# A change to a kernel

A Trainium2 kernel in Tile. Each change is traced through the code before it is run; then its result is given, and at the end why.

## The inputs

From the reference program:

~~~python
kernel_name = 'mk_adaln_attn_ffn_d1_seqx_r4_589c89'
~~~

The reference program's inputs, by name, type and shape:

~~~text
x: float32 [8, 512, 256]
fside_16xSxS_0: float32 [16, 512, 512]
cond_64: float32 [8, 64]
mask_BxS_bk0: bool [8, 512]
L0_cond_g_in: float32 [256]
L0_cond_null_attn_bias: float32 [16]
L0_cond_Wq: float32 [256, 1024]
L0_cond_Wkv: float32 [256, 128]
L0_cond_Wo: float32 [1024, 256]
L0_cond_g_out: float32 [256]
L0_attn_Wq: float32 [256, 256]
L0_attn_bq: float32 [256]
L0_attn_Wdown: float32 [256, 64]
L0_attn_bdown: float32 [64]
L0_attn_Wup: float32 [64, 512]
L0_attn_bup: float32 [512]
L0_attn_Wout: float32 [256, 256]
L0_attn_bout: float32 [256]
L0_cond2_wt: float32 [8, 256]
L0_cond2_wg: float32 [8, 64]
L0_cond2_w_gate: float32 [8, 256, 128]
L0_cond2_w_up: float32 [8, 256, 128]
L0_cond2_w_down: float32 [8, 128, 256]
L0_cond2_sw_gate: float32 [256, 256]
L0_cond2_sw_up: float32 [256, 256]
L0_cond2_sw_down: float32 [256, 256]
L0_ffn_in_proj_w: float32 [768, 256]
L0_ffn_in_proj_b: float32 [768]
L0_ffn_out_proj_w: float32 [256, 256]
L0_ffn_out_proj_b: float32 [256]
L0_ffn_ln1_g: float32 [256]
L0_ffn_ln1_b: float32 [256]
L0_ffn_ln2_g: float32 [256]
L0_ffn_ln2_b: float32 [256]
L0_ffn_w_group: float32 [256, 4]
L0_ffn_b_group: float32 [4]
L0_ffn_w_expert: float32 [4, 256, 2]
L0_ffn_b_expert: float32 [4, 2]
L0_ffn_w1: float32 [8, 256, 512]
L0_ffn_b1: float32 [8, 512]
L0_ffn_w2: float32 [8, 512, 256]
L0_ffn_b2: float32 [8, 256]
~~~

## The kernel

This version passes the check below. Parts that the changes do not touch are left out, as marked.

~~~python
from contextlib import ExitStack
from itertools import chain
import concourse.bass as bass
import concourse.tile as tile
from concourse import mybir
from concourse.masks import make_identity
from concourse._compat import with_exitstack
F32 = mybir.dt.float32
U8 = mybir.dt.uint8
AF = mybir.ActivationFunctionType
ALU = mybir.AluOpType
AX = mybir.AxisListType
PSUM = bass.MemoryType.PSUM
P = 128
B, S, D = 8, 512, 256
NT = S // P
KD = D // P
H = 16
DH = 64
HD = 16
E = 8
F = 512
EPS = 1e-5
MASKED = -1.0e30
@with_exitstack
def tile_adaln_attn_ffn(ctx: ExitStack, tc: tile.TileContext, a: dict, out: bass.AP):
    nc = tc.nc
    def bc(ap, axis, n):
        v = ap.unsqueeze(axis)
        shape = list(v.shape)
        shape[axis] = n
        return v.to_broadcast(shape)
    def copy(k, dst, src):
        if k % 2:
            nc.scalar.copy(dst, src)
        else:
            nc.vector.tensor_copy(dst, src)
    def weave(main, side, n):
        for _ in main:
            for _ in range(n):
                next(side, None)
        for _ in side:
            pass
    keep = ctx.enter_context(tc.tile_pool(name="keep", bufs=1))
    ident = keep.tile([P, P], F32, name="ident", tag="ident")
    make_identity(nc, ident)
    cst = keep.tile([P, 270], F32, name="cst", tag="cst")
# ... lines 48 to 51 left out
    rank8, rank4, rank2 = cst[:, 256:264], cst[:, 264:268], cst[:, 268:270]
    mhalf = keep.tile([P, 4], F32, name="mhalf", tag="mhalf")
    nc.vector.memset(mhalf, -0.5)
    x1 = [keep.tile([P, NT, D], F32, name=f"x1_{b}", tag=f"x1_{b}") for b in range(B)]
    def ln_stats(pool, srcs):
        n = len(srcs)
        mv = pool.tile([P, n, 2], F32, name="ln_mv", tag="ln_mv", bufs=3)
        for t, s in enumerate(srcs):
            st = pool.tile([P, 6], F32, name="ln_st", tag="ln_st", bufs=3)
            nc.vector.bn_stats(st, s)
            nc.vector.bn_aggr(mv[:, t, :], st)
        ve = pool.tile([P, n], F32, name="ln_ve", tag="ln_ve", bufs=3)
        nc.vector.tensor_scalar(ve, mv[:, :, 1], EPS, None, ALU.add)
        rs = pool.tile([P, n], F32, name="ln_rs", tag="ln_rs", bufs=3)
        nc.gpsimd.tensor_tensor(rs, ve, mhalf[:, :n], ALU.pow)
        return mv, rs
    def rows_of(vec, n=P):
        return vec.partition_broadcast(n)
    def cols_of(vec):
        return vec.rearrange("(k p) -> p k", p=P)
    with ExitStack() as ph:
        wp = ph.enter_context(tc.tile_pool(name="a_w", bufs=1, reuse_waits="tile"))
        kvp = ph.enter_context(tc.tile_pool(name="a_kv", bufs=1, reuse_waits="tile"))
        bp_ = ph.enter_context(tc.tile_pool(name="a_bias", bufs=4, reuse_waits="tile"))
        wk = ph.enter_context(tc.tile_pool(name="a_wk", bufs=2, reuse_waits="tile"))
        ps_s = ph.enter_context(tc.tile_pool(name="a_ps_s", bufs=2, space=PSUM))
        ps_t = ph.enter_context(tc.tile_pool(name="a_ps_t", bufs=2, space=PSUM))
        ps_o = ph.enter_context(tc.tile_pool(name="a_ps_o", bufs=2, space=PSUM))
        ps_m = ph.enter_context(tc.tile_pool(name="a_ps_m", bufs=2, space=PSUM))
        def wtile(shape, name):
            return wp.tile(shape, F32, name=name, tag=name)
        def load(name, shape, src, eng=None):
            t = wtile(shape, name)
            (eng or nc.sync).dma_start(t, src)
            return t
        def wload(name, src, cols):
            n = src.shape[0] // P
            return load(name, [P, n, cols], src.rearrange("(k p) n -> p k n", p=P))
        x_pairs = {}
        def load_x(i, bp):
            xp = wk.tile([P, 2, D], F32, name="xp", tag="xp", bufs=3)
            nc.sync.dma_start(
                xp, a["x"][2 * bp : 2 * bp + 2, i * P : (i + 1) * P, :].rearrange("b p c -> p b c")
            )
            x_pairs[i, bp] = xp
        load_x(0, 0)
        with nc.allow_non_contiguous_dma(reason="small vectors by partition"):
# ... lines 99 to 118 left out
        kT = [kvp.tile([65, S], F32, name=f"kT{b}", tag=f"kT{b}") for b in range(B)]
        vs = [kvp.tile([P, NT, DH], F32, name=f"v{b}", tag=f"v{b}") for b in range(B)]
        for b in range(B):
            m8 = wk.tile([65, S], U8, name="m8", tag="m8")
# ... lines 123 to 127 left out
        for k in range(KD):
            pr = wk.tile([P, H, DH], F32, name="wn_pr", tag="prod")
# ... lines 130 to 140 left out
        def load_bias(i):
            tiles = {}
            w = (i + 1) * P
            for g in range(2):
                for j in range(2):
                    bt = bp_.tile([P, 4, S], F32, name="bt", tag="bt")
# ... lines 147 to 159 left out
        def prepare(i, bp):
            xp = x_pairs[i, bp]
            mv, rs = ln_stats(wk, [xp[:, t, :] for t in range(2)])
            xh = wk.tile([P, 2, D], F32, name="xh", tag="xh", bufs=1)
# ... lines 164 to 168 left out
            pt = ps_m.tile([P, KD, 2, P], F32, name="pt_x", tag="m")
# ... lines 170 to 172 left out
            xT = wk.tile([P, KD, 2 * P], F32, name="xT", tag="xT")
# ... lines 174 to 177 left out
            pk = ps_m.tile([DH, 2, P], F32, name="pk", tag="m")
# ... lines 179 to 188 left out
            pv = ps_m.tile([P, 2, DH + H], F32, name="pv", tag="m")
# ... lines 190 to 199 left out
            nsn = wk.tile([P, 2, H], F32, name="nsn", tag="nsn")
# ... lines 201 to 206 left out
        def queries(xT):
            qT = {}
            for g in range(2):
                for j in range(2):
                    qT[g, j] = wk.tile([65, 4, 2 * P], F32, name="qT", tag="qT", bufs=4)
                    nc.gpsimd.memset(qT[g, j][64:65, :, :], 1.0)
                for c in range(2):
                    pq = ps_m.tile([P, 2, 2 * P], F32, name="pq", tag="m")
# ... lines 215 to 229 left out
        def attend(i, b, bl, qT, nsn, bias, oT):
            w = (i + 1) * P
            st = [
                {
                    n: wk.tile([P, 2, 4], F32, name=n, tag=n, bufs=3)
# ... lines 235 to 243 left out
            def scores(g, j):
                ss = rows[g, j] = []
                for h in range(4):
                    pss = ps_s.tile([P, S], F32, name="pss", tag="s")
# ... lines 248 to 254 left out
                    s = wk.tile([P, S], F32, name="s", tag="s", bufs=8)
# ... lines 256 to 278 left out
            def apply(g, j):
                ss = rows.pop((g, j))
                if j == 0:
                    pos[g] = ps_o.tile([P, 4 * P], F32, name="po", tag="o")
                for kt in range(i + 1):
                    pst = ps_t.tile([P, 4, P], F32, name="pst", tag="t")
                    for h in range(4):
                        nc.tensor.transpose(pst[:, h, :], ss[h][:, kt * P : (kt + 1) * P], ident)
                    pT = wk.tile([P, 4 * P], F32, name="pT", tag="pT", bufs=4)
# ... lines 288 to 295 left out
            def normalize(g):
# ... lines 297 to 301 left out
                prt = ps_m.tile([8, P], F32, name="prt", tag="m")
                nc.tensor.transpose(prt, rc.rearrange("p j h -> p (j h)"), ident)
                rT = wk.tile([8, P], F32, name="rT", tag="rT")
                nc.vector.tensor_copy(rT, prt)
                prb = ps_m.tile([P, 4, P], F32, name="prb", tag="m")
# ... lines 307 to 310 left out
                rb = wk.tile([P, 4 * P], F32, name="rb", tag="rb", bufs=1)
# ... lines 312 to 326 left out
        def over_heads(i, b, bl, oT):
            pc = ps_m.tile([P, D], F32, name="pc", tag="m")
# ... lines 329 to 332 left out
            cn = wk.tile([P, D], F32, name="cn", tag="cn", bufs=1)
            nc.vector.tensor_scalar(cn, pc, mv[:, 0, 0:1], rs[:, 0:1], ALU.subtract, ALU.mult)
            pct = ps_m.tile([P, KD, P], F32, name="pct", tag="m")
            for k in range(KD):
                nc.tensor.transpose(pct[:, k, :], cn[:, k * P : (k + 1) * P], ident)
            cT = wk.tile([P, KD, P], F32, name="cT", tag="cT")
# ... lines 339 to 341 left out
            qk = wk.tile([P, 2, H, HD], F32, name="qk", tag="qk")
            v = wk.tile([P, H, HD], F32, name="v_h", tag="v_h")
            pq = ps_m.tile([P, D], F32, name="pq_h", tag="m")
# ... lines 345 to 347 left out
            pl = ps_m.tile([64, P], F32, name="pl", tag="m")
            for k in range(KD):
                nc.tensor.matmul(pl, awd[:, k, :], cT[:, k, :], start=(k == 0), stop=(k == KD - 1))
            lat = wk.tile([64, P], F32, name="lat", tag="lat", bufs=1)
            nc.vector.tensor_scalar(lat, pl, bdown, None, ALU.add)
            pkv = ps_m.tile([P, H, 2, HD], F32, name="pkv", tag="m")
# ... lines 354 to 358 left out
            ra = wk.tile([P, 2 * H, HD], F32, name="ra", tag="ra", bufs=1)
            rb = wk.tile([P, 2 * H, HD], F32, name="rb_h", tag="rb_h", bufs=1)
# ... lines 361 to 371 left out
            at = wk.tile([P, H, H], F32, name="at", tag="at", bufs=1)
            kk = ra[:, H:, :]
            for c in range(4):
                pr = wk.tile([P, 4, H, HD], F32, name="pr", tag="prod")
# ... lines 376 to 379 left out
            hm = wk.tile([P, H], F32, name="hm", tag="hm")
# ... lines 381 to 383 left out
            hs = wk.tile([P, H], F32, name="hs", tag="hs")
# ... lines 385 to 388 left out
            oh = wk.tile([P, H, HD], F32, name="oh", tag="oh")
            vv = v.rearrange("p g d -> p d g")
            for c in range(4):
                pr = wk.tile([P, 4, HD, H], F32, name="pr2", tag="prod")
# ... lines 393 to 398 left out
        def into_x1(i, b, bl):
            oh = results.pop(0)
            poT = ps_m.tile([P, KD, P], F32, name="poT", tag="m")
# ... lines 402 to 404 left out
            ohT = wk.tile([P, KD, P], F32, name="ohT", tag="ohT", bufs=1)
            nc.scalar.copy(ohT, poT)
            px = ps_m.tile([P, D], F32, name="px", tag="m")
# ... lines 408 to 414 left out
        for _ in prepare(*steps[0]):
            pass
        bias = None
        behind = last = iter(())
        for n, (i, bp) in enumerate(steps):
            if bp == 0:
                bias = load_bias(i)
            nxt = steps[n + 1] if n + 1 < len(steps) else None
            if nxt:
                load_x(*nxt)
            xT, nsn = ready.pop((i, bp))
            qT = queries(xT)
            for bl in range(2):
                b = 2 * bp + bl
                if bl and nxt:
                    behind = chain(behind, prepare(*nxt))
                oT = wk.tile([P, 8, P], F32, name="oT", tag="oT", bufs=1)
                weave(attend(i, b, bl, qT, nsn, bias, oT), behind, 2)
                behind = chain(last, over_heads(i, b, bl, oT))
                last = into_x1(i, b, bl)
        for _ in chain(behind, last):
            pass
    mid = ctx.enter_context(tc.tile_pool(name="mid", bufs=1, reuse_waits="tile"))
    x2 = [mid.tile([P, NT, D], F32, name=f"x2_{b}", tag=f"x2_{b}") for b in range(B)]
    def transposed(pool, ps, src, tag, bufs=1):
        dst = pool.tile([P, KD, S], F32, name=tag, tag=tag, bufs=bufs)
        for k in range(KD):
            pt = ps.tile([P, NT, P], F32, name="pt_" + tag, tag="t")
            for t in range(NT):
                nc.tensor.transpose(pt[:, t, :], src[:, t, k * P : (k + 1) * P], ident)
            copy(k, dst[:, k, :], pt.rearrange("p t q -> p (t q)"))
        return dst
    def first_max(pool, src, rank, tag):
        p, n, w = src.shape
        m = pool.tile([p, n], F32, name="fm_m" + tag, tag="fm_m" + tag)
        nc.vector.tensor_reduce(m, src, AX.X, ALU.max)
        oh = pool.tile([p, n, w], F32, name="fm_o" + tag, tag="fm_o" + tag)
        nc.vector.tensor_tensor(oh, src, bc(m, 2, w), ALU.is_equal)
        nc.vector.tensor_tensor(oh, oh, bc(rank, 1, n), ALU.mult)
        r = pool.tile([p, n], F32, name="fm_r" + tag, tag="fm_r" + tag)
        nc.vector.tensor_reduce(r, oh, AX.X, ALU.max)
        nc.vector.tensor_tensor(oh, oh, bc(r, 2, w), ALU.is_equal)
        return oh, m
    with ExitStack() as ph:
        wp = ph.enter_context(tc.tile_pool(name="b_w", bufs=1, reuse_waits="tile"))
        wk = ph.enter_context(tc.tile_pool(name="b_wk", bufs=2, reuse_waits="tile"))
        ps_s = ph.enter_context(tc.tile_pool(name="b_ps_s", bufs=3, space=PSUM))
        ps_t = ph.enter_context(tc.tile_pool(name="b_ps_t", bufs=2, space=PSUM))
        ps_o = ph.enter_context(tc.tile_pool(name="b_ps_o", bufs=1, space=PSUM))
        ps_m = ph.enter_context(tc.tile_pool(name="b_ps_m", bufs=2, space=PSUM))
        def load(name, shape, src, eng=None):
            t = wp.tile(shape, F32, name=name, tag=name)
            (eng or nc.sync).dma_start(t, src)
            return t
        def wload(name, src, cols):
            n = src.shape[0] // P
            return load(name, [P, n, cols], src.rearrange("(k p) n -> p k n", p=P))
        with nc.allow_non_contiguous_dma(reason="small vectors by partition"):
            wtT = wload("wtT", a["wtT"], E)
            wgT = load("wgT", [64, E], a["wgT"], nc.scalar)
# ... lines 475 to 494 left out
        def route(b, xT):
            gb = wk.tile([64, P], F32, name="gb", tag="gb")
            nc.vector.tensor_copy(gb, gT[:, b : b + 1].to_broadcast([64, P]))
            pl = ps_m.tile([P, NT, E], F32, name="pl_r", tag="m")
            for t in range(NT):
                for k in range(KD):
                    nc.tensor.matmul(
                        pl[:, t, :], xT[:, k, t * P : (t + 1) * P], wtT[:, k, :], start=(k == 0), stop=False
                    )
                nc.tensor.matmul(pl[:, t, :], gb, wgT, start=False, stop=True)
            m = wk.tile([P, NT], F32, name="r_m", tag="r_m")
            nc.vector.tensor_reduce(m, pl, AX.X, ALU.max)
            sc = wk.tile([P, NT, E], F32, name="r_sc", tag="r_sc")
            nc.vector.tensor_tensor(sc, pl, bc(m, 2, E), ALU.subtract)
            nc.scalar.activation(sc, sc, AF.Exp, scale=0.5)
            nc.vector.tensor_reduce(m, sc, AX.X, ALU.add)
            nc.vector.reciprocal(m, m)
            nc.vector.tensor_tensor(sc, sc, bc(m, 2, E), ALU.mult)
            o1, m1 = first_max(wk, sc, rank8, "1")
            s2 = wk.tile([P, NT, E], F32, name="r_s2", tag="r_s2")
            nc.vector.scalar_tensor_tensor(s2, o1, -2.0, sc, ALU.mult, ALU.add)
            o2, m2 = first_max(wk, s2, rank8, "2")
            den = wk.tile([P, NT], F32, name="r_den", tag="r_den")
            nc.vector.tensor_tensor(den, m1, m2, ALU.add)
            nc.vector.tensor_scalar(den, den, 1e-20, None, ALU.add)
            nc.vector.reciprocal(den, den)
            nc.vector.tensor_tensor(m1, m1, den, ALU.mult)
            nc.vector.tensor_tensor(m2, m2, den, ALU.mult)
            nc.vector.tensor_tensor(o1, o1, bc(m1, 2, E), ALU.mult)
            nc.vector.tensor_tensor(o2, o2, bc(m2, 2, E), ALU.mult)
            nc.vector.tensor_tensor(o1, o1, o2, ALU.add)
            return o1
        def gated(xT, wg_, wu_):
            pg = ps_m.tile([P, S], F32, name="pg", tag="m")
            for k in range(KD):
                nc.tensor.matmul(pg, wg_[:, k, :], xT[:, k, :], start=(k == 0), stop=(k == KD - 1))
            hh = wk.tile([P, S], F32, name="hh", tag="hh", bufs=3)
            nc.scalar.mul(hh, pg, 0.01)
            nc.vector.tensor_tensor(hh, hh, pg, ALU.max)
            pu = ps_m.tile([P, S], F32, name="pu", tag="m")
            for k in range(KD):
                nc.tensor.matmul(pu, wu_[:, k, :], xT[:, k, :], start=(k == 0), stop=(k == KD - 1))
            nc.vector.tensor_tensor(hh, hh, pu, ALU.mult)
            return hh
        def experts(b, y):
            xT = transposed(wk, ps_t, x1[b], "x1T")
            cw = route(b, xT)
            hs = [gated(xT, swg[:, :, c * P : (c + 1) * P], swu[:, :, c * P : (c + 1) * P]) for c in range(2)]
            for u in range(2):
                pd = ps_m.tile([P, 2, D], F32, name="pd", tag="m")
                for t in range(2):
                    q = (2 * u + t) * P
                    for c in range(2):
                        nc.tensor.matmul(
                            pd[:, t, :], hs[c][:, q : q + P], swd[:, c, :], start=(c == 0), stop=(c == 1)
                        )
                nc.scalar.copy(y[:, 2 * u : 2 * u + 2, :], pd)
            yield
            for e in range(E):
                h = gated(xT, wge[e], wue[e])
                for u in range(2):
                    pd = ps_m.tile([P, 2, D], F32, name="pd", tag="m")
                    for t in range(2):
                        q = (2 * u + t) * P
                        nc.tensor.matmul(pd[:, t, :], h[:, q : q + P], wde[e], start=True, stop=True)
                    for t in range(2):
                        yt = y[:, 2 * u + t, :]
                        nc.vector.scalar_tensor_tensor(
                            yt, pd[:, t, :], cw[:, 2 * u + t, e : e + 1], yt, ALU.mult, ALU.add
                        )
                yield
        def self_attention(b, y):
            yT = transposed(wk, ps_t, y, "yT")
            v = wk.tile([P, NT, H * 32], F32, name="v_s", tag="v_s", bufs=1)
            for t in range(NT):
                pv = ps_m.tile([P, 512], F32, name="pv_s", tag="m")
# ... lines 571 to 576 left out
            for g in range(4):
                gs = slice(g * P, (g + 1) * P)
                pq = ps_m.tile([P, S], F32, name="pq_s", tag="m")
                for k in range(KD):
                    nc.tensor.matmul(pq, wqp[:, k, gs], yT[:, k, :], start=(k == 0), stop=(k == KD - 1))
                q = wk.tile([P, S], F32, name="q_s", tag="q_s")
                nc.vector.tensor_scalar(q, pq, bqp[:, g : g + 1], HD**-0.5, ALU.add, ALU.mult)
                pk = ps_m.tile([P, S], F32, name="pk_s", tag="m")
                for k in range(KD):
                    nc.tensor.matmul(pk, wkp[:, k, gs], yT[:, k, :], start=(k == 0), stop=(k == KD - 1))
                kk = wk.tile([P, S], F32, name="k_s", tag="k_s")
                nc.scalar.activation(kk, pk, AF.Identity, bias=bkp[:, g : g + 1])
                po = ps_o.tile([P, S], F32, name="po_s", tag="o")
                for pair in range(2):
                    pT = [
                        wk.tile([P, NT, S], F32, name="pT_s", tag="pT_s", bufs=4) for _ in range(2)
                    ]
                    for t in range(NT):
                        nm = wk.tile([P, 2], F32, name="nm", tag="nm", bufs=4)
                        for u in range(2):
                            r = slice((2 * pair + u) * 32, (2 * pair + u) * 32 + 32)
                            pss = ps_s.tile([P, S], F32, name="pss", tag="s")
# ... lines 599 to 602 left out
                            s = wk.tile([P, S], F32, name="s_s", tag="s_s", bufs=4)
                            nc.scalar.activation(s, pss, AF.Exp, bias=nm[:, u : u + 1])
                            pst = ps_t.tile([P, NT, P], F32, name="pst", tag="t")
# ... lines 606 to 619 left out
                oT = wk.tile([P, S], F32, name="oT_s", tag="oT_s", bufs=4)
                nc.scalar.copy(oT, po)
                prs = ps_m.tile([P, S], F32, name="prs", tag="m")
                nc.tensor.matmul(prs, selb, oT, start=True, stop=True)
                rs = wk.tile([P, S], F32, name="rs_s", tag="rs_s", bufs=1)
                nc.vector.reciprocal(rs, prs)
                nc.gpsimd.tensor_tensor(oT, oT, rs, ALU.mult)
                oTs.append(oT)
                yield
            for t in range(NT):
                px = ps_m.tile([P, D], F32, name="px_s", tag="m")
# ... lines 631 to 633 left out
                nc.vector.tensor_tensor(yt, px, yt, ALU.add)
                nc.gpsimd.tensor_tensor(yt, yt, bo_bc, ALU.add)
            mv, rs = ln_stats(wk, [y[:, t, :] for t in range(NT)])
            for t in range(NT):
                z = x2[b][:, t, :]
                nc.vector.tensor_scalar(
                    z, y[:, t, :], mv[:, t, 0:1], rs[:, t : t + 1], ALU.subtract, ALU.mult
                )
                nc.gpsimd.tensor_tensor(z, z, g1_bc, ALU.mult)
                nc.gpsimd.tensor_tensor(z, z, b1_bc, ALU.add)
        def mixed(b):
            if b == B:
                return None, iter(())
            y = wk.tile([P, NT, D], F32, name="y", tag="y")
            return y, experts(b, y)
        y, steps = mixed(0)
        for _ in steps:
# ... lines 651 to 655 left out
    with ExitStack() as ph:
        wp = ph.enter_context(tc.tile_pool(name="c_w", bufs=1, reuse_waits="tile"))
        wk = ph.enter_context(tc.tile_pool(name="c_wk", bufs=2, reuse_waits="tile"))
        ps_t = ph.enter_context(tc.tile_pool(name="c_ps_t", bufs=2, space=PSUM))
        ps_h = ph.enter_context(tc.tile_pool(name="c_ps_h", bufs=3, space=PSUM))
        ps_y = ph.enter_context(tc.tile_pool(name="c_ps_y", bufs=3, space=PSUM))
        def load(name, shape, src, eng=None):
            t = wp.tile(shape, F32, name=name, tag=name)
            (eng or nc.sync).dma_start(t, src)
            return t
        with nc.allow_non_contiguous_dma(reason="small vectors by partition"):
            wr = load("wr", [P, KD, 12], a["w_route"].rearrange("(k p) n -> p k n", p=P))
            b1c = load("b1c", [P, 4 * E], a["b1"].rearrange("e (c p) -> p (e c)", p=P), nc.scalar)
        br_bc = load("br_bc", [P, 12], rows_of(a["b_route"]), nc.scalar)
        b2r = load("b2r", [E, D], a["b2"], nc.scalar)
        g2_bc = load("g2_bc", [P, D], rows_of(a["ln2_g"]), nc.scalar)
        b2_bc = load("b2_bc", [P, D], rows_of(a["ln2_b"]), nc.scalar)
        w1, w2 = [], []
        for e in range(E):
            w1.append(load(f"w1_{e}", [P, KD, F], a["w1"][e].rearrange("(k p) f -> p k f", p=P)))
            w2.append(load(f"w2_{e}", [P, 4, D], a["w2"][e].rearrange("(c p) d -> p c d", p=P)))
        def route2(xT):
            pl = ps_t.tile([P, NT, 12], F32, name="pl_g", tag="t")
            for t in range(NT):
                for k in range(KD):
                    nc.tensor.matmul(
                        pl[:, t, :], xT[:, k, t * P : (t + 1) * P], wr[:, k, :], start=(k == 0), stop=(k == KD - 1)
                    )
            gl = wk.tile([P, NT, 4], F32, name="gl", tag="gl")
            nc.vector.tensor_tensor(gl, pl[:, :, 0:4], bc(br_bc[:, 0:4], 1, NT), ALU.add)
            el = wk.tile([P, NT * 4, 2], F32, name="el", tag="el")
            nc.vector.tensor_tensor(
                el.rearrange("p (t g) e -> p t (g e)", t=NT), pl[:, :, 4:12], bc(br_bc[:, 4:12], 1, NT), ALU.add
            )
            def best(l, rank, tag):
                p, n, w = l.shape
                m = wk.tile([p, n], F32, name="b_m" + tag, tag="b_m" + tag)
                nc.vector.tensor_reduce(m, l, AX.X, ALU.max)
                nc.vector.tensor_tensor(l, l, bc(m, 2, w), ALU.subtract)
                nc.scalar.activation(l, l, AF.Exp)
                nc.vector.tensor_reduce(m, l, AX.X, ALU.add)
                nc.vector.reciprocal(m, m)
                nc.vector.tensor_tensor(l, l, bc(m, 2, w), ALU.mult)
                return first_max(wk, l, rank, tag)
            og, pg = best(gl, rank4, "g")
            oe, pe = best(el, rank2, "e")
            nc.vector.tensor_tensor(og, og, bc(pg, 2, 4), ALU.mult)
            ogf = og.rearrange("p t g -> p (t g)")
            nc.vector.tensor_tensor(pe, pe, ogf, ALU.mult)
            nc.vector.tensor_tensor(oe, oe, bc(pe, 2, 2), ALU.mult)
            return oe.rearrange("p (t g) e -> p t (g e)", t=NT)
        def finish(b):
            xT = transposed(wk, ps_t, x2[b], "x2T", bufs=2)
            cw = route2(xT)
            pcT = ps_t.tile([E, NT, P], F32, name="pcT", tag="t")
            for t in range(NT):
                nc.tensor.transpose(pcT[:, t, :], cw[:, t, :], ident)
            cwT = wk.tile([E, NT, P], F32, name="cwT", tag="cwT")
            nc.vector.tensor_copy(cwT, pcT)
            acc = wk.tile([P, NT, D], F32, name="acc", tag="acc")
            for u in range(2):
                py = ps_y.tile([P, 2, D], F32, name="py", tag="y")
                for t in range(2):
                    nc.tensor.matmul(py[:, t, :], cwT[:, 2 * u + t, :], b2r, start=True, stop=True)
                nc.vector.tensor_tensor(
                    acc[:, 2 * u : 2 * u + 2, :], py, x2[b][:, 2 * u : 2 * u + 2, :], ALU.add
                )
            for e in range(E):
                h = wk.tile([P, 4, S], F32, name="h_e", tag="h_e", bufs=3)
                for c in range(4):
                    ph_ = ps_h.tile([P, S], F32, name="ph", tag="h")
                    for k in range(KD):
                        nc.tensor.matmul(
                            ph_, w1[e][:, k, c * P : (c + 1) * P], xT[:, k, :], start=(k == 0), stop=(k == KD - 1)
                        )
                    bcol = b1c[:, 4 * e + c : 4 * e + c + 1]
                    if c % 2:
                        nc.vector.tensor_scalar(h[:, c, :], ph_, bcol, 0.0, ALU.add, ALU.max)
                    else:
                        nc.scalar.activation(h[:, c, :], ph_, AF.Relu, bias=bcol)
                for u in range(2):
                    py = ps_y.tile([P, 2, D], F32, name="py", tag="y")
                    for t in range(2):
                        q = (2 * u + t) * P
                        for c in range(4):
                            nc.tensor.matmul(
                                py[:, t, :], h[:, c, q : q + P], w2[e][:, c, :], start=(c == 0), stop=(c == 3)
                            )
                    for t in range(2):
                        at_ = acc[:, 2 * u + t, :]
                        nc.vector.scalar_tensor_tensor(
                            at_, py[:, t, :], cw[:, 2 * u + t, e : e + 1], at_, ALU.mult, ALU.add
                        )
            mv, rs = ln_stats(wk, [acc[:, t, :] for t in range(NT)])
            for t in range(NT):
                z = acc[:, t, :]
                nc.vector.tensor_scalar(z, z, mv[:, t, 0:1], rs[:, t : t + 1], ALU.subtract, ALU.mult)
                nc.gpsimd.tensor_tensor(z, z, g2_bc, ALU.mult)
                nc.gpsimd.tensor_tensor(z, z, b2_bc, ALU.add)
                nc.gpsimd.tensor_tensor(z, z, x1[b][:, t, :], ALU.add)
            nc.sync.dma_start(out[b].rearrange("(t p) c -> p t c", p=P), acc)
        for b in range(B):
            finish(b)
def _arrays(i):
    import numpy as np
    f = {k: np.asarray(v) for k, v in i.items()}
    def heads32(w):
        p = np.zeros((w.shape[0], H, 32), w.dtype)
        p[:, :, :HD] = w.reshape(w.shape[0], H, HD)
        return p.reshape(w.shape[0], H * 32)
    wi, bi = f["L0_ffn_in_proj_w"], f["L0_ffn_in_proj_b"]
    o = {
# ... lines 768 to 835 left out
def kernel(**inputs):
# ... lines 837 to 842 left out
    for name, v in _arrays(inputs).items():
        arrays[f"in_{name}_dram"] = v
        args[name] = nc.dram_tensor(
            f"in_{name}_dram", v.shape, mybir.dt.from_np(v.dtype), kind="ExternalInput"
        ).ap()
    out = nc.dram_tensor("out_0_dram", (B, S, D), F32, kind="ExternalOutput").ap()
# ... lines 849 to 853 left out
~~~

## The check

Each version is built for the chip and then run in the instruction-level simulator with its race detector on. The run must end, and the outputs must be finite and agree with the reference within bounds. A version can fail by a data race, a semaphore race, a deadlock, NaN or inf, wrong values, a read of memory that it has not written, or a refusal by the build. The simulator fills memory that was never written with NaN and refuses most reads of bytes that still belong to an earlier tile. Tile gives a tile its slot at its first write; tiles of one tag take their slots in the order in which the code first writes them, while other ready work may be reordered; a deadlock over slots is found when the kernel is built. The race detector takes semaphore waits and drains, with what follows from them, as order. Queue order serves between TensorE's matmuls and transposes, except in the row-tile case below; on another engine it does not order a compute instruction's write after an earlier compute instruction's read, whatever the distance. It also counts as data races, when nothing orders them, two engines on one PSUM bank and 32-partition quadrant, reads included; two matmuls from different row tiles of one tiling mode into one bank and quadrant; and two Pool instructions in which different Q7 cores both read or both write the same 16 partitions, the cores being counted from each operand's start partition. A wait on an engine's compute instruction covers its earlier compute instructions. Most reads of SBUF or PSUM bytes last written under another tensor's name are refused, padding included.

## Change 1, to the kernel above

~~~diff
--- before.py
+++ after.py
@@ -7,6 +7,7 @@
 from concourse._compat import with_exitstack
 F32 = mybir.dt.float32
 U8 = mybir.dt.uint8
+I32 = mybir.dt.int32
 AF = mybir.ActivationFunctionType
 ALU = mybir.AluOpType
 AX = mybir.AxisListType
@@ -22,6 +23,10 @@
 F = 512
 EPS = 1e-5
 MASKED = -1.0e30
+TILE_BITS = 8
+TILE = 1 << TILE_BITS
+TILES = (B * S - E) // TILE + E
+ROW = 2 * D + 16
 @with_exitstack
 def tile_adaln_attn_ffn(ctx: ExitStack, tc: tile.TileContext, a: dict, out: bass.AP):
     nc = tc.nc
@@ -435,11 +440,32 @@
         for _ in chain(behind, last):
             pass
     mid = ctx.enter_context(tc.tile_pool(name="mid", bufs=1, reuse_waits="tile"))
-    x2 = [mid.tile([P, NT, D], F32, name=f"x2_{b}", tag=f"x2_{b}") for b in range(B)]
-    def transposed(pool, ps, src, tag, bufs=1):
+    dram = ctx.enter_context(tc.tile_pool(name="dram", bufs=1, space=bass.MemoryType.DRAM))
+    rows_d = dram.tile([E * B * S + TILES * TILE, ROW], F32, name="rows", tag="rows")
+    w_chosen = mid.tile([P, KD, 12], F32, name="wr", tag="wr")
+    with nc.allow_non_contiguous_dma(reason="narrow rows"):
+        nc.sync.dma_start(w_chosen, a["w_route"].rearrange("(k p) n -> p k n", p=P))
+    br_bc = mid.tile([P, 12], F32, name="br_bc", tag="br_bc")
+    nc.scalar.dma_start(br_bc, rows_of(a["b_route"]))
+    before = mid.tile([P, P], F32, name="before", tag="before")
+    nc.gpsimd.memset(before, 1.0)
+    nc.gpsimd.affine_select(
+        out=before, in_=before, pattern=[[1, P]], compare_op=ALU.is_gt, fill=0.0, base=0, channel_multiplier=-1
+    )
+    every = mid.tile([P, P], F32, name="every", tag="every")
+    nc.gpsimd.memset(every, 1.0)
+    token_id = mid.tile([P, B, NT], I32, name="token_id", tag="token_id")
+    nc.gpsimd.iota(token_id, pattern=[[P, B * NT]], base=0, channel_multiplier=1)
+    e_base = mid.tile([P, E], F32, name="e_base", tag="e_base")
+    nc.gpsimd.iota(
+        e_base, pattern=[[B * S, E]], base=0, channel_multiplier=0, allow_small_or_imprecise_dtypes=True
+    )
+    sofar = mid.tile([P, NT + 1, E], F32, name="sofar", tag="sofar")
+    nc.gpsimd.memset(sofar, 0.0)
+    def transposed(pool, ps, src, tag, bufs=1, ps_tag="t"):
         dst = pool.tile([P, KD, S], F32, name=tag, tag=tag, bufs=bufs)
         for k in range(KD):
-            pt = ps.tile([P, NT, P], F32, name="pt_" + tag, tag="t")
+            pt = ps.tile([P, NT, P], F32, name="pt_" + tag, tag=ps_tag)
             for t in range(NT):
                 nc.tensor.transpose(pt[:, t, :], src[:, t, k * P : (k + 1) * P], ident)
             copy(k, dst[:, k, :], pt.rearrange("p t q -> p (t q)"))
@@ -455,6 +481,71 @@
         nc.vector.tensor_reduce(r, oh, AX.X, ALU.max)
         nc.vector.tensor_tensor(oh, oh, bc(r, 2, w), ALU.is_equal)
         return oh, m
+    def choose(wk, ps, tag, xT):
+        pl = ps.tile([P, NT, 12], F32, name="pl_g", tag=tag)
+        for t in range(NT):
+            for k in range(KD):
+                nc.tensor.matmul(
+                    pl[:, t, :], xT[:, k, t * P : (t + 1) * P], w_chosen[:, k, :], start=(k == 0), stop=(k == KD - 1)
+                )
+        gl = wk.tile([P, NT, 4], F32, name="gl", tag="gl", bufs=1)
+        nc.vector.tensor_tensor(gl, pl[:, :, 0:4], bc(br_bc[:, 0:4], 1, NT), ALU.add)
+        el = wk.tile([P, NT * 4, 2], F32, name="el", tag="el", bufs=1)
+        nc.vector.tensor_tensor(
+            el.rearrange("p (t g) e -> p t (g e)", t=NT), pl[:, :, 4:12], bc(br_bc[:, 4:12], 1, NT), ALU.add
+        )
+        def best(l, rank, tag):
+            p, n, w = l.shape
+            m = wk.tile([p, n], F32, name="b_m" + tag, tag="b_m" + tag, bufs=1)
+            nc.vector.tensor_reduce(m, l, AX.X, ALU.max)
+            nc.vector.tensor_tensor(l, l, bc(m, 2, w), ALU.subtract)
+            nc.scalar.activation(l, l, AF.Exp)
+            nc.vector.tensor_reduce(m, l, AX.X, ALU.add)
+            nc.vector.reciprocal(m, m)
+            nc.vector.tensor_tensor(l, l, bc(m, 2, w), ALU.mult)
+            return first_max(wk, l, rank, tag)
+        og, pg = best(gl, rank4, "g")
+        oe, pe = best(el, rank2, "e")
+        ogf = og.rearrange("p t g -> p (t g)")
+        nc.vector.tensor_tensor(oe, oe, bc(ogf, 2, 2), ALU.mult)
+        nc.vector.tensor_tensor(pe, pe, ogf, ALU.mult)
+        pw = wk.tile([P, NT], F32, name="pw", tag="pw", bufs=1)
+        nc.vector.tensor_reduce(pw, pe.rearrange("p (t g) -> p t g", g=4), AX.X, ALU.add)
+        nc.vector.tensor_tensor(pw, pw, pg, ALU.mult)
+        return oe.rearrange("p (t g) e -> p t (g e)", t=NT), pw
+    def alone(dma, key, why):
+        tc.declare_no_dep(dma.ins, group=key, reason=why)
+        tc.add_to_no_dep_group(key, dma.ins)
+    def hand_on_to(wk, ps, tag, b, xr):
+        for t in range(NT):
+            nc.scalar.copy(xr[:, t, D : 2 * D], x1[b][:, t, :])
+        oe, pw = choose(wk, ps, tag, transposed(wk, ps, xr[:, :, 0:D], "x2T", ps_tag=tag))
+        nc.gpsimd.memset(xr[:, :, 2 * D + 2 :], 0.0)
+        nc.vector.tensor_copy(xr[:, :, 2 * D], pw)
+        nc.vector.tensor_copy(xr[:, :, 2 * D + 1].bitcast(I32), token_id[:, b, :])
+        for t in range(NT):
+            nc.vector.tensor_tensor(sofar[:, t + 1, :], sofar[:, t, :], oe[:, t, :], ALU.add)
+        pr = ps.tile([P, NT, E], F32, name="pr_r", tag=tag)
+        nc.tensor.matmul(pr, before, oe, start=True, stop=False)
+        nc.tensor.matmul(pr, every, sofar[:, 0:NT, :], start=False, stop=True)
+        place = wk.tile([P, NT, E], F32, name="place", tag="place", bufs=1)
+        nc.vector.tensor_tensor(place, pr, bc(e_base, 1, NT), ALU.add)
+        nc.vector.tensor_tensor(place, place, oe, ALU.mult)
+        pf = wk.tile([P, NT], F32, name="pf", tag="pf", bufs=1)
+        nc.vector.tensor_reduce(pf, place, AX.X, ALU.add)
+        pi = wk.tile([P, NT], I32, name="pi", tag="pi")
+        nc.vector.tensor_copy(pi, pf)
+        nc.vector.tensor_copy(sofar[:, 0, :], sofar[:, NT, :])
+        for t in range(NT):
+            sc = nc.gpsimd.indirect_dma_start(
+                out=rows_d,
+                out_offset=bass.IndirectOffsetOnAxis(ap=pi[:, t : t + 1], axis=0),
+                in_=xr[:, t, :],
+                in_offset=None,
+                bounds_check=E * B * S - 1,
+                oob_is_err=False,
+            )
+            alone(sc, "rows", "no two tokens have one place")
     with ExitStack() as ph:
         wp = ph.enter_context(tc.tile_pool(name="b_w", bufs=1, reuse_waits="tile"))
         wk = ph.enter_context(tc.tile_pool(name="b_wk", bufs=2, reuse_waits="tile"))
@@ -536,6 +627,8 @@
                 nc.tensor.matmul(pu, wu_[:, k, :], xT[:, k, :], start=(k == 0), stop=(k == KD - 1))
             nc.vector.tensor_tensor(hh, hh, pu, ALU.mult)
             return hh
+        def hand_on(b, xr):
+            hand_on_to(wk, ps_m, "m", b, xr)
         def experts(b, y):
             xT = transposed(wk, ps_t, x1[b], "x1T")
             cw = route(b, xT)
@@ -634,13 +727,15 @@
                 nc.vector.tensor_tensor(yt, px, yt, ALU.add)
                 nc.gpsimd.tensor_tensor(yt, yt, bo_bc, ALU.add)
             mv, rs = ln_stats(wk, [y[:, t, :] for t in range(NT)])
+            xr = wk.tile([P, NT, ROW], F32, name="xr", tag="xr")
             for t in range(NT):
-                z = x2[b][:, t, :]
+                z = xr[:, t, 0:D]
                 nc.vector.tensor_scalar(
                     z, y[:, t, :], mv[:, t, 0:1], rs[:, t : t + 1], ALU.subtract, ALU.mult
                 )
                 nc.gpsimd.tensor_tensor(z, z, g1_bc, ALU.mult)
                 nc.gpsimd.tensor_tensor(z, z, b1_bc, ALU.add)
+            hand_on(b, xr)
         def mixed(b):
             if b == B:
                 return None, iter(())
@@ -657,105 +752,161 @@
         wp = ph.enter_context(tc.tile_pool(name="c_w", bufs=1, reuse_waits="tile"))
         wk = ph.enter_context(tc.tile_pool(name="c_wk", bufs=2, reuse_waits="tile"))
         ps_t = ph.enter_context(tc.tile_pool(name="c_ps_t", bufs=2, space=PSUM))
-        ps_h = ph.enter_context(tc.tile_pool(name="c_ps_h", bufs=3, space=PSUM))
-        ps_y = ph.enter_context(tc.tile_pool(name="c_ps_y", bufs=3, space=PSUM))
-        def load(name, shape, src, eng=None):
-            t = wp.tile(shape, F32, name=name, tag=name)
-            (eng or nc.sync).dma_start(t, src)
+        ps_h = ph.enter_context(tc.tile_pool(name="c_ps_h", bufs=4, space=PSUM))
+        ps_y = ph.enter_context(tc.tile_pool(name="c_ps_y", bufs=2, space=PSUM))
+        b1c = wp.tile([P, E, 4], F32, name="b1c", tag="b1c")
+        with nc.allow_non_contiguous_dma(reason="small vectors by partition"):
+            nc.scalar.dma_start(b1c, a["b1"].rearrange("e (c p) -> p e c", p=P))
+        g2_bc = wp.tile([P, D], F32, name="g2_bc", tag="g2_bc")
+        nc.scalar.dma_start(g2_bc, rows_of(a["ln2_g"]))
+        b2_bc = wp.tile([P, D], F32, name="b2_bc", tag="b2_bc")
+        nc.scalar.dma_start(b2_bc, rows_of(a["ln2_b"]))
+        def small(shape, name, dtype=F32):
+            return wp.tile(shape, dtype, name=name, tag=name)
+        def numbers(name, pattern, shape, cm=0):
+            t = small(shape, name)
+            nc.gpsimd.iota(
+                t, pattern=pattern, base=0, channel_multiplier=cm, allow_small_or_imprecise_dtypes=True
+            )
             return t
-        with nc.allow_non_contiguous_dma(reason="small vectors by partition"):
-            wr = load("wr", [P, KD, 12], a["w_route"].rearrange("(k p) n -> p k n", p=P))
-            b1c = load("b1c", [P, 4 * E], a["b1"].rearrange("e (c p) -> p (e c)", p=P), nc.scalar)
-        br_bc = load("br_bc", [P, 12], rows_of(a["b_route"]), nc.scalar)
-        b2r = load("b2r", [E, D], a["b2"], nc.scalar)
-        g2_bc = load("g2_bc", [P, D], rows_of(a["ln2_g"]), nc.scalar)
-        b2_bc = load("b2_bc", [P, D], rows_of(a["ln2_b"]), nc.scalar)
-        w1, w2 = [], []
-        for e in range(E):
-            w1.append(load(f"w1_{e}", [P, KD, F], a["w1"][e].rearrange("(k p) f -> p k f", p=P)))
-            w2.append(load(f"w2_{e}", [P, 4, D], a["w2"][e].rearrange("(c p) d -> p c d", p=P)))
-        def route2(xT):
-            pl = ps_t.tile([P, NT, 12], F32, name="pl_g", tag="t")
-            for t in range(NT):
+        tile_no = numbers("tile_no", [[1, TILES]], [P, TILES])
+        e_no = numbers("e_no", [[1, E]], [P, E])
+        row_no = numbers("row_no", [[P, TILE // P]], [P, TILE // P], 1)
+        pn = ps_t.tile([P, E], F32, name="pn", tag="t")
+        nc.tensor.matmul(pn, every, sofar[:, 0, :], start=True, stop=True)
+        count = small([P, E], "count")
+        nc.vector.tensor_copy(count, pn)
+        n_i = small([P, E], "n_i", I32)
+        nc.vector.tensor_scalar(n_i, count, float(TILE - 1), None, ALU.add)
+        nc.vector.tensor_scalar(n_i, n_i, TILE_BITS, None, ALU.arith_shift_right)
+        n_t = small([P, E], "n_t")
+        nc.vector.tensor_copy(n_t, n_i)
+        end_t = small([P, E], "end_t")
+        ones8 = every[:, 0:E]
+        nc.vector.tensor_tensor_scan(end_t, ones8, n_t, 0.0, ALU.mult, ALU.add)
+        past = small([P, TILES, E], "past")
+        nc.vector.tensor_tensor(past, bc(end_t, 1, TILES), bc(tile_no, 2, E), ALU.is_le)
+        t_e = small([P, TILES], "t_e")
+        nc.vector.tensor_reduce(t_e, past, AX.X, ALU.add)
+        nc.vector.tensor_scalar(t_e, t_e, float(E - 1), None, ALU.min)
+        is_e = past
+        nc.vector.tensor_tensor(is_e, bc(e_no, 1, TILES), bc(t_e, 2, E), ALU.is_equal)
+        lead = small([P, E], "lead")
+        nc.vector.tensor_tensor(lead, end_t, n_t, ALU.subtract)
+        nc.vector.tensor_scalar(lead, lead, float(TILE), None, ALU.mult)
+        first = small([P, E], "first")
+        nc.vector.tensor_tensor(first, e_base, lead, ALU.subtract)
+        left = small([P, E], "left")
+        nc.vector.tensor_tensor(left, count, lead, ALU.add)
+        def of_tile(v, name):
+            m = wk.tile([P, TILES, E], F32, name="of_t", tag="of_t")
+            nc.vector.tensor_tensor(m, is_e, bc(v, 1, TILES), ALU.mult)
+            t = small([P, TILES], name)
+            nc.vector.tensor_reduce(t, m, AX.X, ALU.add)
+            return t
+        t_start = of_tile(first, "t_start")
+        nc.vector.scalar_tensor_tensor(t_start, tile_no, float(TILE), t_start, ALU.mult, ALU.add)
+        steer = small([P, 2, TILES], "steer", I32)
+        nc.vector.tensor_copy(steer[:, 0, :], t_e)
+        nc.vector.tensor_copy(steer[:, 1, :], t_start)
+        t_left = of_tile(left, "t_left")
+        nc.vector.scalar_tensor_tensor(t_left, tile_no, -float(TILE), t_left, ALU.mult, ALU.add)
+        U = TILE // P
+        void_f = small([P, TILES, U], "void_f")
+        nc.vector.tensor_tensor(void_f, bc(t_left, 2, U), bc(row_no, 1, TILES), ALU.is_le)
+        nc.vector.tensor_scalar(void_f, void_f, -1.0, None, ALU.mult)
+        void = small([P, TILES, U], "void", I32)
+        nc.vector.tensor_copy(void, void_f)
+        out_f = out.rearrange("b s c -> (b s) c")
+        tiles = {}
+        def fetch(j):
+            e = nc.sync.value_load(steer[0:1, 0, j : j + 1], min_val=0, max_val=E - 1)
+            r0 = nc.sync.value_load(steer[0:1, 1, j : j + 1], min_val=0, max_val=E * B * S + (TILES - 1) * TILE)
+            xg = wk.tile([P, U, ROW], F32, name="xg", tag="xg", bufs=4)
+            nc.sync.dma_start(xg, rows_d[bass.ds(r0, TILE), :].rearrange("(u p) c -> p u c", p=P))
+            w1 = wk.tile([P, KD, F], F32, name="w1", tag="w1", bufs=3)
+            nc.sync.dma_start(w1, a["w1"][bass.ds(e, 1)].rearrange("e (k p) f -> p (e k) f", p=P))
+            w2 = wk.tile([P, 4, D], F32, name="w2", tag="w2", bufs=3)
+            nc.sync.dma_start(w2, a["w2"][bass.ds(e, 1)].rearrange("e (c p) d -> p (e c) d", p=P))
+            b2 = wk.tile([P, D], F32, name="b2", tag="b2", bufs=3)
+            nc.sync.dma_start(b2, a["b2"][bass.ds(e, 1), :].rearrange("e d -> (e d)").partition_broadcast(P))
+            bsel = wk.tile([P, 4, E], F32, name="bsel", tag="bsel", bufs=3)
+            nc.vector.tensor_tensor(
+                bsel, b1c.rearrange("p e c -> p c e"), bc(is_e[:, j, :], 1, 4), ALU.mult
+            )
+            b1 = wk.tile([P, 4], F32, name="b1", tag="b1", bufs=3)
+            nc.vector.tensor_reduce(b1, bsel, AX.X, ALU.add)
+            tiles[j] = xg, w1, w2, b2, b1
+        xTs, hs = {}, {}
+        def turn(j):
+            xg = tiles[j][0]
+            xT = xTs[j] = wk.tile([P, KD, TILE], F32, name="xTj", tag="xTj", bufs=2)
+            pt = ps_t.tile([P, KD, U, P], F32, name="pt_j", tag="t")
+            for k in range(KD):
+                for u in range(U):
+                    nc.tensor.transpose(pt[:, k, u, :], xg[:, u, k * P : (k + 1) * P], ident)
+            copy(j, xT.rearrange("p k q -> p (k q)"), pt.rearrange("p k u q -> p (k u q)"))
+        def widen(j):
+            _, w1, _, _, b1 = tiles[j]
+            xT = xTs.pop(j)
+            h = hs[j] = wk.tile([P, 4, TILE], F32, name="h_e", tag="h_e", bufs=3)
+            for c in range(4):
+                ph_ = ps_h.tile([P, TILE], F32, name="ph", tag="h")
                 for k in range(KD):
                     nc.tensor.matmul(
-                        pl[:, t, :], xT[:, k, t * P : (t + 1) * P], wr[:, k, :], start=(k == 0), stop=(k == KD - 1)
+                        ph_, w1[:, k, c * P : (c + 1) * P], xT[:, k, :], start=(k == 0), stop=(k == KD - 1)
                     )
-            gl = wk.tile([P, NT, 4], F32, name="gl", tag="gl")
-            nc.vector.tensor_tensor(gl, pl[:, :, 0:4], bc(br_bc[:, 0:4], 1, NT), ALU.add)
-            el = wk.tile([P, NT * 4, 2], F32, name="el", tag="el")
-            nc.vector.tensor_tensor(
-                el.rearrange("p (t g) e -> p t (g e)", t=NT), pl[:, :, 4:12], bc(br_bc[:, 4:12], 1, NT), ALU.add
-            )
-            def best(l, rank, tag):
-                p, n, w = l.shape
-                m = wk.tile([p, n], F32, name="b_m" + tag, tag="b_m" + tag)
-                nc.vector.tensor_reduce(m, l, AX.X, ALU.max)
-                nc.vector.tensor_tensor(l, l, bc(m, 2, w), ALU.subtract)
-                nc.scalar.activation(l, l, AF.Exp)
-                nc.vector.tensor_reduce(m, l, AX.X, ALU.add)
-                nc.vector.reciprocal(m, m)
-                nc.vector.tensor_tensor(l, l, bc(m, 2, w), ALU.mult)
-                return first_max(wk, l, rank, tag)
-            og, pg = best(gl, rank4, "g")
-            oe, pe = best(el, rank2, "e")
-            nc.vector.tensor_tensor(og, og, bc(pg, 2, 4), ALU.mult)
-            ogf = og.rearrange("p t g -> p (t g)")
-            nc.vector.tensor_tensor(pe, pe, ogf, ALU.mult)
-            nc.vector.tensor_tensor(oe, oe, bc(pe, 2, 2), ALU.mult)
-            return oe.rearrange("p (t g) e -> p t (g e)", t=NT)
-        def finish(b):
-            xT = transposed(wk, ps_t, x2[b], "x2T", bufs=2)
-            cw = route2(xT)
-            pcT = ps_t.tile([E, NT, P], F32, name="pcT", tag="t")
-            for t in range(NT):
-                nc.tensor.transpose(pcT[:, t, :], cw[:, t, :], ident)
-            cwT = wk.tile([E, NT, P], F32, name="cwT", tag="cwT")
-            nc.vector.tensor_copy(cwT, pcT)
-            acc = wk.tile([P, NT, D], F32, name="acc", tag="acc")
-            for u in range(2):
-                py = ps_y.tile([P, 2, D], F32, name="py", tag="y")
-                for t in range(2):
-                    nc.tensor.matmul(py[:, t, :], cwT[:, 2 * u + t, :], b2r, start=True, stop=True)
-                nc.vector.tensor_tensor(
-                    acc[:, 2 * u : 2 * u + 2, :], py, x2[b][:, 2 * u : 2 * u + 2, :], ALU.add
+                if c % 2:
+                    nc.vector.tensor_scalar(h[:, c, :], ph_, b1[:, c : c + 1], 0.0, ALU.add, ALU.max)
+                else:
+                    nc.scalar.activation(h[:, c, :], ph_, AF.Relu, bias=b1[:, c : c + 1])
+        def close(j):
+            xg, _, w2, b2, _ = tiles.pop(j)
+            h = hs.pop(j)
+            py = ps_y.tile([P, U, D], F32, name="py", tag="y")
+            for u in range(U):
+                for c in range(4):
+                    nc.tensor.matmul(
+                        py[:, u, :], h[:, c, u * P : (u + 1) * P], w2[:, c, :], start=(c == 0), stop=(c == 3)
+                    )
+            z = wk.tile([P, U, D], F32, name="z", tag="z", bufs=3)
+            nc.vector.tensor_tensor(z, py, bc(b2, 1, U), ALU.add)
+            for u in range(U):
+                nc.vector.scalar_tensor_tensor(
+                    z[:, u, :], z[:, u, :], xg[:, u, 2 * D : 2 * D + 1], xg[:, u, 0:D], ALU.mult, ALU.add
                 )
-            for e in range(E):
-                h = wk.tile([P, 4, S], F32, name="h_e", tag="h_e", bufs=3)
-                for c in range(4):
-                    ph_ = ps_h.tile([P, S], F32, name="ph", tag="h")
-                    for k in range(KD):
-                        nc.tensor.matmul(
-                            ph_, w1[e][:, k, c * P : (c + 1) * P], xT[:, k, :], start=(k == 0), stop=(k == KD - 1)
-                        )
-                    bcol = b1c[:, 4 * e + c : 4 * e + c + 1]
-                    if c % 2:
-                        nc.vector.tensor_scalar(h[:, c, :], ph_, bcol, 0.0, ALU.add, ALU.max)
-                    else:
-                        nc.scalar.activation(h[:, c, :], ph_, AF.Relu, bias=bcol)
-                for u in range(2):
-                    py = ps_y.tile([P, 2, D], F32, name="py", tag="y")
-                    for t in range(2):
-                        q = (2 * u + t) * P
-                        for c in range(4):
-                            nc.tensor.matmul(
-                                py[:, t, :], h[:, c, q : q + P], w2[e][:, c, :], start=(c == 0), stop=(c == 3)
-                            )
-                    for t in range(2):
-                        at_ = acc[:, 2 * u + t, :]
-                        nc.vector.scalar_tensor_tensor(
-                            at_, py[:, t, :], cw[:, 2 * u + t, e : e + 1], at_, ALU.mult, ALU.add
-                        )
-            mv, rs = ln_stats(wk, [acc[:, t, :] for t in range(NT)])
-            for t in range(NT):
-                z = acc[:, t, :]
-                nc.vector.tensor_scalar(z, z, mv[:, t, 0:1], rs[:, t : t + 1], ALU.subtract, ALU.mult)
-                nc.gpsimd.tensor_tensor(z, z, g2_bc, ALU.mult)
-                nc.gpsimd.tensor_tensor(z, z, b2_bc, ALU.add)
-                nc.gpsimd.tensor_tensor(z, z, x1[b][:, t, :], ALU.add)
-            nc.sync.dma_start(out[b].rearrange("(t p) c -> p t c", p=P), acc)
-        for b in range(B):
-            finish(b)
+            mv, rs = ln_stats(wk, [z[:, u, :] for u in range(U)])
+            for u in range(U):
+                nc.vector.tensor_scalar(
+                    z[:, u, :], z[:, u, :], mv[:, u, 0:1], rs[:, u : u + 1], ALU.subtract, ALU.mult
+                )
+            nc.gpsimd.tensor_tensor(z, z, bc(g2_bc, 1, U), ALU.mult)
+            nc.gpsimd.tensor_tensor(z, z, bc(b2_bc, 1, U), ALU.add)
+            nc.gpsimd.tensor_tensor(z, z, xg[:, :, D : 2 * D], ALU.add)
+            to = wk.tile([P, U], I32, name="to", tag="to", bufs=3)
+            nc.vector.tensor_tensor(to, xg[:, :, 2 * D + 1].bitcast(I32), void[:, j, :], ALU.bitwise_or)
+            for u in range(U):
+                sc = nc.gpsimd.indirect_dma_start(
+                    out=out_f,
+                    out_offset=bass.IndirectOffsetOnAxis(ap=to[:, u : u + 1], axis=0),
+                    in_=z[:, u, :],
+                    in_offset=None,
+                    bounds_check=B * S - 1,
+                    oob_is_err=False,
+                )
+                alone(sc, "out", "each token is in one tile")
+        for j in range(2):
+            fetch(j)
+        turn(0)
+        for j in range(TILES):
+            if j + 2 < TILES:
+                fetch(j + 2)
+            widen(j)
+            if j + 1 < TILES:
+                turn(j + 1)
+            if j:
+                close(j - 1)
+        close(TILES - 1)
 def _arrays(i):
     import numpy as np
     f = {k: np.asarray(v) for k, v in i.items()}
~~~

### Trace

1. The diff in order.
   - Constants: `TILE` = 256, `TILES` = (4096 - 8)//256 + 8 = 23, `ROW` = 528.
   - `mid`: the eight `x2` tiles go. DRAM tile `rows_d` comes in with 8*4096 + 23*256 = 38656 rows of 528 fp32, plus `w_chosen`, `br_bc`, `before`, `every`, `token_id`, `e_base` and `sofar`.
   - `transposed` gains `ps_tag`.
   - `choose`, `alone` and `hand_on_to` are new; `choose` and `hand_on_to` use PSUM tag "m" in phase b.
   - `self_attention` writes `xr` in place of `x2` and calls `hand_on`.
   - Phase c is rewritten: routing tables, `fetch`, `turn`, `widen` and `close`, and a scatter to `out`. PSUM is 2 + 4 + 2 banks.

2. Constants. `affine_select` keeps 1.0 where q - p > 0, so `before` is strictly upper. As lhsT it gives each token q the count of earlier p in its own block. `token_id` is p + 128*(4b + t), the row in `(b s)`. `e_base` is 4096*e. All are written before any use.

3. PSUM and space. `pl_g` is 4*12 columns, `pr_r` 32, `pt_j` 2*2*128 = 512, and `py` 2*256 = 512, so each fits one bank. Phase c takes 2 + 4 + 2 = 8 banks. In phase b, tag "m" is used as two `pt_x2T`, then `pl_g`, then `pr_r`, and each is evacuated before the third is needed. SBUF: `x2` gave back 8*4096 B = 32 KiB; `xr` takes 2*8448 B and `x2T` 4096 B, so there is no growth of note.

4. Is every column of `xr` written before the scatter reads it? Columns 0:256 come from `z`, 256:512 from `nc.scalar.copy(xr[:, t, D : 2 * D], x1[b][:, t, :])`, 512 from `pw`, 513 from `token_id` through a bitcast, and 514:528 from the memset. All 528 are covered, padding included.

5. Row places. For b = 0, `sofar[:,0,:]` is zero; the loop fills indices 1 to 4. The two matmuls into `pr` form one group (start, then stop), and the second adds the counts of earlier blocks. `place` adds `e_base` and is masked by `oe`; the sum is one integer below 32768, exact in fp32. For b = 1, `sofar[:,0,:]` holds the total carried by `nc.vector.tensor_copy(sofar[:, 0, :], sofar[:, NT, :])`. That overwrite follows the matmul read of slots 0 to 3, which Tile tracks. At b = 7 the running total ends at 4096 tokens, so places are unique, as the reason given to `alone` claims.

6. The weight. The old code multiplies `og` by `pg`, `pe` by that, and `oe` by the result. The new `pw` is the sum over groups of `pe`*`og`, times `pg`: the same single product. The bias `b2` is added before the multiply by the weight in `close`, equal to the old `cwT` matmul with `b2r`. The values agree for real tokens.

7. Tile tables. `n_i` = (count + 255) >> 8 in int32. The scan with ones as multiplier gives inclusive ends. `t_e` counts ends at or below j, capped at 7. `t_start` = 4096e - 256*lead + 256j. For j = 0 that is the start of the first expert with tokens. For j = 22 with `t_e` capped at 7, the start is 28672 + 256*(22 - lead_7), at most 28672 + 5632 = 34304, below the `max_val` of 32768 + 5632 = 38400. Reads stay within 38656 rows.

8. Weight fetches. `(e k)` has e of size 1 and merges to one stride; likewise `(e c)` and `(e d)`. `xg` has 4 slots: at trip j, tiles j-1 to j+2 are live, which is four. `w1`, `w2`, `b2` and `b1` have 3 slots. In trip j, `fetch(j + 2)` asks for the slot of tile j-1. `w1` of j-1 was released by `widen(j-1)`. `w2` of j-1 is read in `close(j - 1)`, which comes later in program order.

9. Does that make a slot deadlock for `w2`? At trip j the `w2` DMA of tile j+2 waits on slot (j+2) mod 3 = (j-1) mod 3, held until `close(j-1)`. That close needs `h` of j-1, already made, and `w2` of j-1, already loaded; it needs nothing from the stalled DMA. On the sync queue, items behind it are `b2` of j+2, and later fetches. `bsel` on VectorE is tied to tag slots whose reader `widen(j-1)` is done; `b1` is the same. The stall resolves, with other ready work allowed to proceed, so no cycle appears.

10. Who writes the rows that `fetch` reads? `nc.sync.dma_start(xg, rows_d[bass.ds(r0, TILE), :]...)` takes 256 full rows whatever the count. The only writer of `rows_d` is the `indirect_dma_start` in `hand_on_to`: 8*4*128 = 4096 rows in all. The name is new, so no left-out unchanged line can fill it, and no added line initialises it.

11. Count the reads. 23 tiles read 23*256 = 5888 rows, while only 4096 distinct rows were ever written, and the tiles' ranges do not overlap within an expert. At least 1792 rows read were never written. Example: an expert with 500 tokens has two tiles, 512 rows, of which 12 are blank. Surplus tiles past the last real one read expert 7's region beyond its rows, all 256 blank unless it is full. So the event occurs for every input.

12. Does the void mask close it? `void` becomes -1 for `t_left` <= row, and the bitwise OR makes the index -1 whatever bits the blank row holds, so the store of such rows is meant to be dropped. That guards only the final write. Nothing stops the DMA read, nor `turn`, `widen` and `close` from running over the blank rows: `nc.tensor.transpose(pt[:, k, u, :], xg[:, u, ...], ident)` reads them, then ReLU, `bn_stats` and `pow`. The memory is filled with NaN in the simulator, so these steps carry NaN even if the fetch itself were let through.

13. Remaining places. The scatter into `out` covers each token once. `alone` removes order only inside its group, as printed; whether the fetch still waits on every scatter depends on the builder, and the printed lines do not settle it. PSUM sharing in phase c is tracked by Tile. `bitwise_or` on int32 views is raw-bit, which the Trainium skill's page on DVE scalar operands states as exact.

14. Weighing. Routing arithmetic, slots and PSUM hold. The certain fault is the fetch of at least 1792 unwritten DRAM rows, met at the first partly filled tile; its symptom is an unwritten-memory read, with NaN along the way as the next most likely form. The forecast is failure by the read of never-written memory. A pass remains possible only if blank DRAM rows are tolerated because their stores are masked.

Verdict before the run: it reads memory that it has not written, or goes out of bounds (chance of passing: 27 in 100).

### Result

The version produced NaN or inf.

~~~text
NonfiniteError: rows_11110 has 63888 nan elements, 47.265625%
~~~

## Trying a fix

Steps 10 to 12 found it. `rows_11110` is a 256-row fetch of `rows`: 63888 is 121 rows of 528, and 47.265625% is 121/256. Every row that `fetch` can reach needs a finite value before the scatters, since the counts are known only at run time.

~~~diff
--- before.py
+++ after.py
@@ -443,4 +443,9 @@
     dram = ctx.enter_context(tc.tile_pool(name="dram", bufs=1, space=bass.MemoryType.DRAM))
     rows_d = dram.tile([E * B * S + TILES * TILE, ROW], F32, name="rows", tag="rows")
+    blank = mid.tile([P, ROW], F32, name="blank", tag="blank")
+    nc.gpsimd.memset(blank, 0.0)
+    nc.sync.dma_start(
+        rows_d.rearrange("(n p) c -> p n c", p=P), bc(blank, 1, (E * B * S + TILES * TILE) // P)
+    )
     w_chosen = mid.tile([P, KD, 12], F32, name="wr", tag="wr")
     with nc.allow_non_contiguous_dma(reason="narrow rows"):
~~~

The fill covers 302 blocks of 128 rows, exactly 38656, so every fetched row is finite; void rows stay finite through the norm and are dropped at the store. The fill is outside the group "rows", so Tile should order it before the scatters. `blank` adds 2112 bytes per partition, below what `x2` gave back. Risks are the broadcast DMA's lowering and a hidden race between grouped scatters and fetches. A pass is the likelier outcome. Chance of passing: 77 in 100.

The patched version passed the check.

The patch cures the fault: the run confirms that all 38656 rows, finite from the start, are enough, and no race shows between fill, scatters and fetches. It was not run on a chip. "before the scatters" is not required: `t_start` and the void mask exist before the first `fetch`, so zeros could go to the blank rows there; that variant was not run. The patch writes 4096 rows twice.

## Why change 1 failed

The rule comes from the check: memory never written is NaN, DRAM included. A mask on the output index acts after the read, so it cannot make a source row finite. Before the change, `x2` was written densely and phase c took its tokens from those tiles, with no padding rows.

A chip would read whatever DRAM holds in the blank rows. They are meant to be dropped at the store; whether a NaN among them would spread through the transpose to real tokens is left open by these runs.

The trace in hindsight. The outcome named was not the one reported: step 14 says "its symptom is an unwritten-memory read", while the check reported NaN, which that step ranked second. Steps 10 and 11 decided it. The blank rows number exactly 1792, since the tiles cover every written row.

Step 11 is false in "all 256 blank unless it is full": with 4096 tokens in expert 7, its 16 tiles end at row 32768, and surplus tiles read the extra rows from there, also never written.

Step 9 is false in naming `widen(j-1)` as the reader of `bsel`: its only reader is the `tensor_reduce` into `b1` in `fetch`, and `widen` reads `b1`. Its conclusion holds and does not depend on this: a deadlock over slots is found when the kernel is built, and this version was built and ran.

Step 13 left open whether the fetch waits on the scatters. The patched version passed with the race detector on and the outputs agreed, so in the simulator those reads are ordered, and the stores with index -1 do no harm.

To carry over. When a change pads a scattered DRAM buffer to whole tiles, compare rows written with rows read. Either give the blank rows a value before they are read, as the patch does, or keep them from being read; a mask at the final store does neither.
